# A change to a kernel

A Trainium2 kernel in raw Bass. Each change is traced through the code before it is run; then its result is given, and at the end why.

## The inputs

The reference program's inputs, by name, type and shape:

~~~text
L0_attn_x: float32 [4, 1024, 128]
L0_attn_W_qkv: float32 [384, 128]
L0_attn_W_out: float32 [128, 128]
L0_ffn_w_freq_real: float32 [128, 128]
L0_ffn_w_freq_imag: float32 [128, 128]
L0_ffn_bias: float32 [128]
L1_attn_Wq: float32 [8, 8]
L1_attn_Wk: float32 [8, 8]
L1_attn_Wv: float32 [8, 8]
L1_attn_Wu: float32 [128, 128]
L1_attn_bu: float32 [128]
L1_ffn_wg1: float32 [128, 32]
L1_ffn_bg1: float32 [32]
L1_ffn_wg2: float32 [32, 8]
L1_ffn_w_in: float32 [8, 128, 256]
L1_ffn_w_out: float32 [8, 256, 128]
~~~

## The kernel

This version passes the check below. Parts that the changes do not touch are left out, as marked.

~~~python
import numpy as np
import concourse.bass as bass
from concourse import mybir
from contextlib import ExitStack
FP32 = mybir.dt.float32
BF16 = mybir.dt.bfloat16
INT32 = mybir.dt.int32
ALU = mybir.AluOpType
ACT = mybir.ActivationFunctionType
AX = mybir.AxisListType
B, T, D = 4, 1024, 128
HEADS = 16
DH = D // HEADS
P = 128
TT = T // P
NT = B * TT
E, HID, G = 8, 256, 32
HJ = HID // P
EPS = 1e-5
SCALE = (DH ** -0.5, D ** -0.5)
GH = 4
GROUPS = HEADS // GH
PAIRS = GH // 2
ALL = B * GROUPS
GROUPS_ALL = 2 * ALL
# ... lines 26 to 33 left out
C_ID, C_COS, C_SIN, C_NSIN, C_MASK, C_HEAD, C_TIE, C_END = np.cumsum([0, P, P, P, P, 512, HEADS, 64])
BANK = 512
# ... lines 36 to 55 left out
        for p, k2, f2, col in pieces:
# ... lines 57 to 59 left out
PIECE_ENDS = [max(place(hh, kb, half)[0] for hh in range(GH)) for kb, half in PIECES]
# ... lines 61 to 72 left out
LINES = (
# ... lines 74 to 95 left out
    "uxxruruvxxuruuvvruuruvcrxuuuvOxuuHuvrurvxuxruurvcuurxvruuvruruuvruruuvruuuruvruuuwr",
    "uruvuvruuruvcruuuxxuuuvuHuOuuuvxvruruuvcuruurxvuruvurxuuvruruxruuurvruuvruw",
    "uxruvruvuruuvcruuruvOuruuvuruvuruvcuuHuvruruvuruuuvruruuuvruruuurvuruuwr",
    "uuvuruvruuvcruuurvOuruuvruxuruvuruvcxHuuvruruvuruuuvruruuuvruruuurvuruuwr",
    "uuvuruvruuvcruuurvOuruuvruuxxuuuvuvcHuruuvxruuvruuuvrxuruuvruuuruuruvxruwr",
    "uxuvruvuruxruvcruuurvuOuruuvruuvruuuvcruruuvHuvruruuvruuuruvruuuruvruruuw",
    "uruvuvruuruvcuruurvuOuruuvruuvruuuvcruruuvHuvruruuvruuuruvruuuruvruruuw",
# ... lines 103 to 109 stand in the diff
def preparation(layer, b):
    def halves(which):
        return [("project", layer, b, which, half) for half in (0, 1)]
    def split(which, step):
        return ("split", layer, b, which, step)
    steps = normalisation(2 * layer, b) + [("bias", 2, b)] * layer
    (q0, q1), (k0, k1), (v0, v1) = halves(0), halves(1), halves(2)
    stores = [("store", layer, b, which) for which in (0, 1)]
    if (layer, b) == (0, 0):
        return steps + [q0, q1, k0, k1] + [("part", which, step) for step in range(4) for which in (0, 1)] + stores + [v0, v1]
    return steps + [q0, q1, split(0, 0), k0, split(0, 1), k1, split(0, 2), v0, split(0, 3), v1, split(1, 0), split(1, 1),
                    stores[0], split(1, 2), split(1, 3), stores[1]]
def mixing(layer, b):
    return [("turn_att", layer, b, 0), ("turn_att", layer, b, 1), ("mix", layer, b)] + normalisation(1 + 2 * layer, b)
def steps_between():
    steps = []
    for b in range(B):
        steps += preparation(0, b)
    for b in range(B):
# ... lines 129 to 139 stand in the diff
        "u": [("unit", n, u) for n in range(GROUPS_ALL) for u in range(NU)],
        "r": [("score", n, s) for n in range(GROUPS_ALL) for s in range(len(SCORES))],
        "v": [("values", n, p) for n in range(GROUPS_ALL) for p in range(len(PIECES))],
        "H": [("shift", n) for n in range(GROUPS_ALL)],
        "O": [("out", n) for n in range(GROUPS_ALL)],
        "c": [("copy", n, half) for n in range(GROUPS_ALL) for half in (0, 1)],
        "w": [("rows", n) for n in range(GROUPS_ALL)],
# ... lines 147 to 152 left out
ORDER = whole_order()
RING = [x for x in ORDER if x[0] in ("score", "shift", "out", "mix", "ffn")]
RING_NUMBER = {item: number for number, item in enumerate(RING)}
IN_UNIT_BANKS = ("unit", "turn", "turn_att", "project", "gate", "logits")
UNIT_AT_ORDER = {item: number for number, item in enumerate(x for x in ORDER if x[0] in IN_UNIT_BANKS)}
# ... lines 158 to 164 left out
def at_norm(s, b):
    return NORM_NUMBER[s, b]
# ... lines 167 to 178 left out
        for bank in banks:
            latest[bank] = number + 1
    return out
RING_PLACES = ring_places()
# ... lines 183 to 189 left out
class Memory:
    def __init__(self, nc, ctx):
        def sb(name, shape, dt=FP32):
            return ctx.enter_context(nc.sbuf_tensor(name, shape, dt))
        self.x = sb("x", [P, NT, D])
        self.const = sb("const", [P, int(C_END)])
# ... lines 196 to 205 left out
        self.xn = sb("xn", [P, TT, D])
# ... lines 207 to 210 left out
        self.gate_g = sb("gate_g", [G, T])
        self.logits = sb("logits", [P, NT * E])
# ... lines 213 to 220 left out
        self.hidden = self.probs[:, 4:8, :]
        self.gate = self.probs[:, 8, :].rearrange("p (n c) -> p n c", c=NT * E)
        self.gate_pairs = self.probs[:, 0:4, :].rearrange("p n c -> p (n c)").rearrange("p (n i j) -> p n i j", n=2, j=E)
        self.xn_t_all = self.v[:, :, :].rearrange("p (b t) d -> p b (t d)", b=B)
# ... lines 225 to 232 left out
        self.w_in = sb("w_in", [P, E, HID])
        self.w_out = sb("w_out", [P, E, HJ, D])
        self.wg1 = sb("wg1", [P, G])
        self.bg1 = sb("bg1", [G, 1])
        self.wg2 = sb("wg2", [G, E])
        self.gate_col = sb("gate_col", [P, 3, NT])
        self.psum = ctx.enter_context(nc.psum_tensor("psum", [P, 8, BANK], FP32))
        self.q_dram = [nc.dram_tensor(f"q_split{n}", (HEADS, PARTS, DH, B * T), BF16, kind="Internal").ap() for n in (0, 1)]
        self.k_dram = [nc.dram_tensor(f"k_split{n}", (HEADS, PARTS, DH, B * T), BF16, kind="Internal").ap() for n in (0, 1)]
Q0, K0, V0, O0, Q1, K1, V1, O1, CIRC = range(9)
def past(count):
    return count + 1
# ... lines 245 to 251 stand in the diff
    loaded, head_loaded, repeated, made, used, half, ready = (
        sem(n) for n in ("setup_loaded", "setup_w8_loaded", "setup_w8_repeated", "setup_psum", "setup_evacuated",
                         "setup_half", "setup_ready"))
    x_loaded, own = sem("setup_x_loaded"), sem("setup_memset")
    with nc.Block() as block:
        @block.sync
        def _(sp):
            sp.dma_start(m.const[:, :], dram["consts"]).then_inc(loaded, 16)
            sp.dma_start(m.raw[:, 0:3, :], dram["L0_attn_W_qkv"].rearrange("(n o) c -> o n c", o=P)).then_inc(loaded, 16)
            sp.dma_start(m.raw[:, 3, :], dram["L0_attn_W_out"]).then_inc(loaded, 16)
            sp.dma_start(m.raw[:, 4, :], dram["L1_attn_Wu"]).then_inc(loaded, 16)
            sp.dma_start(m.raw[:, 5, :], dram["L0_ffn_w_freq_real"]).then_inc(loaded, 16)
            sp.dma_start(m.raw[:, 6, :], dram["L0_ffn_w_freq_imag"]).then_inc(loaded, 16)
            sp.dma_start(m.x[:, :, :], dram["L0_attn_x"].rearrange("b (t p) d -> p (b t) d", p=P)).then_inc(x_loaded, 16)
            for semaphore in phase_semaphores:
                sp.sem_inc(semaphore, 1)
            sp.wait_ge(x_loaded, 16)
        @block.scalar
        def _(act):
            for n, name in enumerate(("L1_attn_Wq", "L1_attn_Wk", "L1_attn_Wv")):
                act.dma_start(m.w8[:, n, :], dram[name]).then_inc(head_loaded, 16)
            act.dma_start(m.bias_ffn[:, :], dram["L0_ffn_bias"].rearrange("(a d) -> a d", a=1).broadcast_to([P, D])).then_inc(m.late_loaded, 16)
            act.dma_start(m.bias_u[:, :], dram["L1_attn_bu"].rearrange("(a d) -> a d", a=1).broadcast_to([P, D])).then_inc(m.late_loaded, 16)
            act.dma_start(m.wg1[:, :], dram["L1_ffn_wg1"]).then_inc(m.late_loaded, 16)
            act.dma_start(m.bg1[:, :], dram["L1_ffn_bg1"].rearrange("(g a) -> g a", a=1)).then_inc(m.late_loaded, 16)
            act.dma_start(m.wg2[:, :], dram["L1_ffn_wg2"]).then_inc(m.late_loaded, 16)
        @block.gpsimd
        def _(pool):
            nc.gpsimd.memset(m.vg[:, :, :, :, :], 0.0).then_inc(own, 1)
            nc.gpsimd.memset(m.block_max[:, :, :, :, :, :, :].rearrange("p n h e a i k -> p (n h e a i k)"), -3.0e38).then_inc(own, 1)
            k_words = m.k_rows[:, :, :, :].rearrange("p g h t -> p (g h t)").bitcast(FP32)
            pool.wait_ge(own, 2)
            for e in (0, 1):
                nc.gpsimd.memset(k_words[ROW_TILE * e + 32:ROW_TILE * (e + 1), :], TWO_ONES).then_inc(own, 1)
            pool.wait_ge(own, 4)
            nc.gpsimd.memset(m.vg[:, :, :, :, DH:DH + 1], 1.0).then_inc(own, 1)
            pool.wait_ge(own, 5)
        @block.vector
        def _(dve):
            dve.wait_ge(head_loaded, 3 * 16)
            for n in range(3):
                nc.vector.tensor_copy(m.w8r[:, n, :, :], m.w8[:, n, :].unsqueeze(1).broadcast_to([DH, HEADS, DH])).then_inc(repeated, 1)
            dve.wait_ge(loaded, 6 * 16)
            nc.vector.tensor_copy(m.ident_bf[:, :], ident).then_inc(ready, 1)
            nc.vector.tensor_copy(m.mask[:, :, :].rearrange("p a b -> p (a b)"), m.const[:, C_MASK:C_HEAD]).then_inc(ready, 1)
            dve.wait_ge(made, 1)
            nc.vector.tensor_copy(m.w[:, Q0:O0 + 1, :].rearrange("p a b -> p (a b)"), m.psum[:, 0, :]).then_inc(used, 1)
            dve.wait_ge(made, 2)
            for n in range(3):
                nc.vector.tensor_tensor(
                    m.w[:, Q1 + n, :].rearrange("p (h o) -> p h o", o=DH),
                    m.psum[:, 1, n * DH:(n + 1) * DH].unsqueeze(1).broadcast_to([P, HEADS, DH]),
                    m.const[:, C_HEAD:C_TIE].unsqueeze(2).broadcast_to([P, HEADS, DH]), ALU.mult).then_inc(used, 1)
            nc.vector.tensor_copy(m.w[:, O1, :], m.psum[:, 1, P:2 * P]).then_inc(used, 1)
            dve.wait_ge(made, 3)
            nc.vector.tensor_copy(m.dft[:, :, :].rearrange("p a b -> p (a b)"), m.psum[:, 2, 0:2 * P]).then_inc(half, 1)
            dve.wait_ge(made, 4)
            nc.vector.tensor_scalar(m.w[:, CIRC, :], m.psum[:, 3, 0:P], 1.0 / D, None, ALU.mult).then_inc(used, 1)
            dve.wait_ge(used, 6)
            dve.wait_ge(ready, 2)
        @block.tensor
        def _(pe):
            pe.wait_ge(loaded, 6 * 16)
            for n in range(4):
                last = nc.tensor.transpose(m.psum[:, 0, n * P:(n + 1) * P], m.raw[:, n, :], ident)
            last.then_inc(made, 1)
            pe.wait_ge(repeated, 3)
            for n in range(3):
                nc.tensor.matmul(m.psum[:, 1, n * DH:(n + 1) * DH], m.w8r[:, n, :, :].rearrange("o h c -> o (h c)"),
                                 ident[0:DH, 0:DH], start=True, stop=True)
            nc.tensor.transpose(m.psum[:, 1, P:2 * P], m.raw[:, 4, :], ident).then_inc(made, 1)
            real, imag = m.raw[:, 5, :], m.raw[:, 6, :]
            nc.tensor.matmul(m.psum[:, 2, 0:P], real, cos, start=True, stop=False)
            nc.tensor.matmul(m.psum[:, 2, 0:P], imag, sin, start=False, stop=True)
            nc.tensor.matmul(m.psum[:, 2, P:2 * P], imag, cos, start=True, stop=False)
            nc.tensor.matmul(m.psum[:, 2, P:2 * P], real, nsin, start=False, stop=True).then_inc(made, 1)
            pe.wait_ge(half, 1)
            nc.tensor.matmul(m.psum[:, 3, 0:P], m.dft[:, 0, :], cos, start=True, stop=False)
            nc.tensor.matmul(m.psum[:, 3, 0:P], m.dft[:, 1, :], nsin, start=False, stop=True).then_inc(made, 1)
# ... lines 331 to 341 stand in the diff
                    for d in (m.q_dram[layer], m.k_dram[layer]))
    for e in (0, 1):
        for first, count in ((0, 3), (3, 2), (5, 1)):
            at = ROW_TILE * e + first * DH
            engine.dma_start(m.q_rows[at:at + count * DH, g, :, :],
                             src_q[e, 0:count].rearrange("r d h t -> (r d) h t")).then_inc(rows_loaded[g], 16)
# ... lines 348 to 358 stand in the diff
        return slice(b * TT, (b + 1) * TT)
    def reciprocal_deviations(ops, engine, item):
        at, b = at_norm(*item[1:]), item[2]
        y, half, step = m.rstd[:, tokens(b)], m.newton[:, 1, :], m.newton[:, 2, :]
        ops.tensor_scalar(half, m.newton[:, 0, :], -0.5, None, ALU.mult).then_inc(polish, 1)
        ops.tensor_scalar(y, m.seed[:, at % 2, :].bitcast(FP32), SEED_SCALE, None, ALU.mult).then_inc(polish, 1)
        for n in range(NEWTON):
            engine.wait_ge(polish, past(POLISH * at + 4 * n + 2))
            ops.tensor_tensor(step, y, y, ALU.mult).then_inc(polish, 1)
            engine.wait_ge(polish, past(POLISH * at + 4 * n + 3))
            ops.tensor_tensor(step, step, half, ALU.mult).then_inc(polish, 1)
            engine.wait_ge(polish, past(POLISH * at + 4 * n + 4))
            ops.tensor_scalar(step, step, 1.5, None, ALU.add).then_inc(polish, 1)
            engine.wait_ge(polish, past(POLISH * at + 4 * n + 5))
            done = ops.tensor_tensor(y, y, step, ALU.mult)
            done.then_inc(polish if n + 1 < NEWTON else rstd_ready, 1)
    with nc.Block() as block:
        @block.sync
        def _(sp):
            for item in ORDER:
                kind = item[0]
                if kind == "store":
                    layer, b, which = item[1:]
                    if (layer, b) == (0, 0):
                        sp.wait_ge(cast_made, past(3 + which))
                        sp.wait_ge(rest_made, past(3 + which))
                    else:
                        sp.wait_ge(split_done, past(at_split(layer, b, which) + 1))
                    dest = (m.q_dram, m.k_dram)[which][layer].rearrange("h r d (b t) -> r b h d t", b=B)
                    heads, done = (slice(0, GH), first_stored) if (layer, b) == (0, 0) else (slice(0, HEADS), stored)
                    for part in range(PARTS):
                        sp.dma_start(dest[part, b, heads], m.parts[heads.start * DH:heads.stop * DH, which, part, :]).then_inc(done, 16)
                elif kind == "rows":
                    n = item[1]
                    if n == 0:
                        sp.wait_ge(first_stored, past(STORES))
                    else:
                        sp.wait_ge(stored, past(STORES * (n // GROUPS + 1)))
                    if n >= GROUPS:
                        sp.wait_ge(bank_filled, past(UNIT_AT_ORDER["unit", n - GROUPS, NU - 1] + 1))
                    load_rows(m, sp, n, rows_loaded)
                    if n == 0:
                        for which, dram_parts in enumerate((m.q_dram[0], m.k_dram[0])):
                            dest = dram_parts.rearrange("h r d (b t) -> r b h d t", b=B)
                            for part in range(PARTS):
                                sp.dma_start(dest[part, 0, GH:HEADS], m.parts[GH * DH:P, which, part, :]).then_inc(stored, 16)
                    if n == GROUPS:
                        sp.dma_start(m.w_in[:, :, :], dram["L1_ffn_w_in"].rearrange("e d h -> d e h")).then_inc(m.late_loaded, 16)
                        sp.dma_start(m.w_out[:, :, :, :], dram["L1_ffn_w_out"].rearrange("e (j h) d -> h e j d", h=P)).then_inc(m.late_loaded, 16)
                elif kind == "shift":
                    n = item[1]
                    sp.wait_ge(ring_read, past(RING_NUMBER[item] + 1))
                    for e in (0, 1):
# ... lines 412 to 417 stand in the diff
                sp.wait_ge(rows_loaded[g], past(ROW_LOADS * 2 * B))
            sp.wait_ge(m.late_loaded, (2 + 5) * 16)
        @block.tensor
        def _(pe):
            def rows_of(e, shifted):
                return slice(ROW_TILE * e, ROW_TILE * e + SHIFT_ROW + (SHIFT if shifted else 0))
            def ring_bank(item):
                bank, before = RING_PLACES[RING_NUMBER[item]]
                if before > 0:
                    pe.wait_ge(ring_read, past(before))
                return bank
            def unit_bank(item):
                number = UNIT_AT_ORDER[item]
                if number >= UNIT_DEPTH:
                    pe.wait_ge(bank_read, past(number - UNIT_DEPTH + 1))
                return UNIT_AT[number % UNIT_DEPTH]
            def scores(item):
# ... lines 435 to 440 left out
                for at, (pair, f, e) in enumerate(SCORES[s]):
                    col = 0
# ... lines 443 to 445 left out
                for col, at, pair, f, e, i, k0, w in sorted(pieces):
# ... lines 447 to 455 left out
                    done = nc.tensor.matmul(m.psum[:, bank, col:col + w], m.q_rows[rows_of(e, False), buf, pair, i * P:(i + 1) * P],
# ... lines 457 to 464 left out
            def outputs(item):
# ... lines 466 to 468 left out
                for t in range(TT):
                    done = nc.tensor.transpose(m.psum[:, bank + t // 4, t % 4 * P:(t % 4 + 1) * P],
                                               m.out_t[:, n % 2, t * P:(t + 1) * P], ident)
                done.then_inc(ring_filled, 1)
            def score_unit(item):
# ... lines 474 to 479 left out
                for pair, kb, half, col in PAIR_BANKS[u // 2]:
                    q0, w = queries(kb, half)
                    done = nc.tensor.matmul(m.psum[:, bank, col:col + w],
# ... lines 483 to 485 left out
            def values(item):
                n, piece = item[1:]
                kb, half = PIECES[piece]
                last = PIECE_ENDS[piece]
# ... lines 490 to 498 left out
                for hh in range(GH):
                    pb, col = place(hh, kb, half)
                    done = nc.tensor.matmul(
# ... lines 502 to 505 left out
            def turn(item, src):
                bank = unit_bank(item)
                for t in range(4):
                    done = nc.tensor.transpose(m.psum[:, bank, t * P:(t + 1) * P], src[:, 4 * item[3] + t, :], ident)
                done.then_inc(bank_filled, 1)
            def project(item):
# ... lines 512 to 515 left out
                if which < 2:
                    done = nc.tensor.matmul(m.psum[:, bank, :], weight, m.xn_t[:, half * BANK:(half + 1) * BANK], start=True, stop=True)
                else:
                    for t in range(4):
                        done = nc.tensor.matmul(m.psum[:, bank, t * P:(t + 1) * P], m.xn_t[:, half * BANK + t * P:half * BANK + (t + 1) * P],
                                                weight, start=True, stop=True)
                done.then_inc(bank_filled, 1)
            def project_tokens(item, src_t, weight):
                bank = ring_bank(item)
                for t in range(TT):
                    done = nc.tensor.matmul(m.psum[:, bank + t // 4, t % 4 * P:(t % 4 + 1) * P], src_t[:, t * P:(t + 1) * P],
                                            weight, start=True, stop=True)
                done.then_inc(ring_filled, 1)
            for item in ORDER:
# ... lines 530 to 554 left out
                elif kind == "ffn":
                    pe.wait_ge(bank_read, past(UNIT_AT_ORDER["turn", 1, item[1], 1] + 1))
                    project_tokens(item, m.xn_t, m.w[:, CIRC, :])
                elif kind == "gate":
                    b, half = item[1:]
                    pe.wait_ge(bank_read, past(UNIT_AT_ORDER["turn", 3, b, half] + 1))
                    bank = unit_bank(item)
                    nc.tensor.matmul(m.psum[0:G, bank, :], m.wg1[:, :], m.xn_t_all[:, b, half * BANK:(half + 1) * BANK],
                                     start=True, stop=True).then_inc(bank_filled, 1)
                elif kind == "logits":
                    b = item[1]
                    pe.wait_ge(bank_read, past(UNIT_AT_ORDER["gate", b, 1] + 1))
                    bank = unit_bank(item)
                    for t in range(TT):
# ... lines 569 to 574 stand in the diff
                number = UNIT_AT_ORDER[item]
                act.wait_ge(bank_filled, past(number + 1))
                nc.scalar.activation(out, m.psum[rows, UNIT_AT[number % UNIT_DEPTH], 0:columns], function, **more).then_inc(bank_read, 1)
            flat = m.probs[:, :, :].rearrange("p n c -> p (n c)")
            for index, item in enumerate(ORDER):
                kind = item[0]
                if kind == "unit":
                    n, u = item[1:]
                    if pieces_before_slot(n, u) > 0:
                        act.wait_ge(values_done, past(pieces_before_slot(n, u)))
                    at = (n * BANKS + u) % (2 * SLOTS) * BANK
                    evacuate(item, flat[:, at:at + BANK], ACT.Exp)
                elif kind == "copy":
                    n, half = item[1:]
                    act.wait_ge(values_done, past(NB * n + HALF_END[half] + 1))
# ... lines 590 to 609 left out
                elif kind == "project":
                    layer, b, which, half = item[1:]
                    if which < 2:
                        if (layer, b) == (0, 1):
                            act.wait_ge(rest_made, past(3 + which))
                        elif (layer, b) != (0, 0):
                            before = (layer * B + b - 1) // B, (b - 1) % B
                            act.wait_ge(split_done, past(at_split(*before, which) + 1))
                        evacuate(item, m.qk[:, which, half * BANK:(half + 1) * BANK], scale=(SCALE[layer], 1.0)[which])
                    else:
                        if layer == 1:
                            act.wait_ge(vg_ready, past(GROUPS * (b + 1)))
                        evacuate(item, m.v[:, tokens(b), :].rearrange("p t d -> p (t d)")[:, half * BANK:(half + 1) * BANK])
                elif kind == "part":
                    which, step = item[1:]
                    if step == 0:
                        act.wait_ge(bank_read, past(UNIT_AT_ORDER["project", 0, 0, which, 1] + 1))
                        nc.scalar.activation(m.parts[:, which, 0, :], m.qk[:, which, :], ACT.Copy).then_inc(cast_made, 1)
                    elif step == 2:
                        act.wait_ge(rest_made, past(which + 1))
                        nc.scalar.activation(m.parts[:, which, 1, :], m.qk[:, which, :], ACT.Copy).then_inc(cast_made, 1)
                elif kind == "gate":
                    b, half = item[1:]
                    if b > 0:
                        act.wait_ge(bank_filled, past(UNIT_AT_ORDER["logits", b - 1] + 1))
# ... lines 635 to 640 stand in the diff
            def lay_values(n):
                layer, b, g = n // ALL, n // GROUPS % B, n % GROUPS
                pool.wait_ge(bank_read, past(UNIT_AT_ORDER["project", layer, b, 2, 1] + 1))
                if n > 1:
                    pool.wait_ge(values_done, past(NB * (n - 1)))
                nc.gpsimd.tensor_copy(m.vg[:, n % 2, :, :, 0:DH], v[:, b, g]).then_inc(vg_ready, 1)
            split_steps = 0
            for index, item in enumerate(ORDER):
                kind = item[0]
                if kind == "unit":
# ... lines 651 to 657 left out
                    cols = masked_columns(pb)
# ... lines 659 to 672 left out
                elif kind == "norm" and not on_vector(*item[1:3]):
# ... lines 674 to 678 left out
                    for t in range(4 * half, 4 * half + 4):
                        n = b * TT + t
                        done = nc.gpsimd.tensor_scalar(m.xn[:, t, :], m.x[:, n, :], m.mv[:, n, 0:1], m.rstd[:, n:n + 1],
                                                       ALU.subtract, ALU.mult)
                    done.then_inc(normalised, 1)
                elif kind == "bias":
                    s, b = item[1:]
                    pool.wait_ge(normalised, past(2 * at_norm(s, b) + 2))
                    bias = (None, m.bias_ffn, m.bias_u)[s]
# ... lines 688 to 691 left out
                elif kind == "split":
                    layer, b, which, step = item[1:]
# ... lines 694 to 709 left out
        def _(dve):
# ... lines 711 to 739 left out
            def add(b, bank):
# ... lines 741 to 743 left out
            for index, item in enumerate(ORDER):
# ... lines 745 to 801 left out
                elif kind == "norm" and on_vector(*item[1:3]):
# ... lines 803 to 805 left out
                    if half == 0 and reader:
                        dve.wait_ge(bank_filled, past(UNIT_AT_ORDER[reader] + 1))
                    for t in range(4 * half, 4 * half + 4):
                        n = b * TT + t
                        done = nc.vector.tensor_scalar(m.xn[:, t, :], m.x[:, n, :], m.mv[:, n, 0:1], m.rstd[:, n:n + 1],
                                                       ALU.subtract, ALU.mult)
                    done.then_inc(normalised, 1)
                elif kind == "part":
                    which, step = item[1:]
                    if step == 1:
                        dve.wait_ge(cast_made, past(which + 1))
                        nc.vector.tensor_tensor(m.qk[:, which, :], m.qk[:, which, :], m.parts[:, which, 0, :], ALU.subtract).then_inc(rest_made, 1)
                    elif step == 3:
# ... lines 819 to 927 stand in the diff
            return ctx.enter_context(nc.semaphore(name))
        m = Memory(nc, ctx)
# ... lines 930 to 939 stand in the diff
    cos, sin = np.cos(angle), np.sin(angle)
    row = n[:, None] % ROW_TILE
    mask = np.concatenate([n[None, :] == row, n[None, :] == row + ROW_TILE,
                           np.where(n[None, :] > row, LOW, 0.0), np.where(n[None, :] > row + ROW_TILE, LOW, 0.0)], axis=1)
    head = (n[:, None] // DH == np.arange(HEADS)[None, :])
    e = np.arange(E)
    tie = np.broadcast_to((e[None, :] < e[:, None]).reshape(1, E * E), (P, E * E))
    return np.concatenate([np.eye(P), cos, sin, -sin, mask, head, tie], axis=1).astype(np.float32)
# ... lines 948 to 950 left out
def kernel(**inputs):
# ... lines 952 to 954 left out
    arrays, dram = {}, {}
    for name in INPUTS:
        a = np.ascontiguousarray(inputs[name])
        arrays[f"in_{name}"] = a
        dram[name] = nc.dram_tensor(f"in_{name}", a.shape, mybir.dt.from_np(a.dtype), kind="ExternalInput").ap()
    arrays["in_consts"] = constants()
    dram["consts"] = nc.dram_tensor("in_consts", arrays["in_consts"].shape, FP32, kind="ExternalInput").ap()
# ... lines 962 to 965 left out
~~~

## The check

Each version is built for the chip and then run in the instruction-level simulator with its race detector on. The run must end, and the outputs must be finite and agree with the reference within bounds. A version can fail by a data race, a semaphore race, a deadlock, NaN or inf, wrong values, a read of memory that it has not written, or a refusal by the build. The simulator fills memory that was never written with NaN and refuses most reads of bytes that still belong to an earlier tile.

## Change 1, to the kernel above

~~~diff
--- before.py
+++ after.py
@@ -103,7 +103,7 @@
     "uruvuvruuruvcuruurvuOuruuvruxruuuvruvcruxuvHruuruvruuvruuuruvruruuurvuruuwr",
     "uuvuruvruuvcruuurvOuruuvruuxxuuuvuvcHuruuvxruuvruuuvrxuruuvruuuruuruvxrur",
     "uxuvruvuruxruvcruuurvuOuruuvruuvruuuvcuuuvHuvuuuvuuuuvuuuuvuuu",
-    "uuvuvuuvcuuuvOuuuvvuuuvcuuuvuuuuvuuuuvuuuuvuuuuvuuuxxvvvcOxxxxxxxxxxxxxxxxxxx",
+    "uuvuvuuvcuuuvOuuuvvuuuvcuuuvuuuuvuuuuvuuuuvuuuuvuuuxxvvvcOxxxxxxxxxxxxxx",
 )
 def normalisation(s, b):
     return [("stats", s, b), ("rstd", s, b), ("norm", s, b, 0), ("norm", s, b, 1), ("turn", s, b, 0), ("turn", s, b, 1)]
@@ -129,11 +129,10 @@
         steps += mixing(0, b) + [("bias", 1, b), ("ffn", b)] + preparation(1, b)
     for b in range(B - 1):
         steps += mixing(1, b)
-    last = mixing(1, B - 1)
-    hidden = [[("gate", b, 0), ("gate", b, 1)] for b in range(B)]
-    logits = [("logits", b) for b in range(B)]
-    steps += hidden[0] + last[:7] + [logits[0]] + hidden[1] + [logits[1]] + hidden[2] + last[7:]
-    steps += [logits[2]] + hidden[3] + [logits[3]]
+    last = mixing(1, B - 1)[:-2]
+    hidden = [[("gate", b, 0), ("gate", b, 1)] for b in range(B - 1)]
+    logits = [("logits", b) for b in range(B - 1)]
+    steps += hidden[0] + last + [logits[0]] + hidden[1] + [logits[1]] + hidden[2] + [logits[2]]
     return steps
 def whole_order():
     streams = {
@@ -245,7 +244,6 @@
 def stand(engine, semaphore, value, passed):
     engine.wait_ge(semaphore, past(value))
     engine.sem_inc(passed, 1)
-EXPERT_SEMAPHORES = ("logits_moved", "gate_exp", "gate_step", "hidden_made", "gelu_done", "expert_made", "mixed", "stored")
 def setup(nc, m, dram, sem, phase_semaphores):
     ident = m.const[:, C_ID:C_COS]
     cos, sin, nsin = (m.const[:, c:c + P] for c in (C_COS, C_SIN, C_NSIN))
@@ -331,11 +329,17 @@
 SEMAPHORES = ("ring_filled", "ring_read", "shift_ready", "shift_loaded", "rows_loaded0", "rows_loaded1", "rows_loaded2",
               "rows_loaded3", "bank_filled", "bank_read", "masked", "values_done", "vg_ready", "out_copied", "den_ready",
               "max_step", "ln_step", "rstd_ready", "normalised", "biased", "cast_made", "rest_made",
-              "split_step", "split_done", "stored", "seed_made", "polish", "first_stored")
+              "split_step", "split_done", "stored", "seed_made", "polish", "first_stored",
+              "late_filled", "late_read", "logits_moved", "gate_exp", "gate_step", "gates_made", "hidden_made", "gelu_done",
+              "expert_made", "mixed", "out_stored")
 ROW_LOADS = 2 * (3 + len(K_PART)) * 16
 NEWTON = 3
 POLISH = 4 * NEWTON + 1
 SEED_SCALE = 2.0 ** -65 / 1.485
+GELUS = E * HJ
+LATE_TURN, LATE_GATE, LATE_LOGITS = 3, 4, 5
+LATE = B - 1
+LATE_STEPS = {LATE_TURN: 2, LATE_GATE: 4, LATE_LOGITS: 5}
 def load_rows(m, engine, n, rows_loaded):
     layer, b, g = n // ALL, n // GROUPS % B, n % GROUPS
     src_q, src_k = (d.rearrange("(g h e) r d (b t) -> g b e r d h t", h=PAIRS, e=2, b=B)[g, b]
@@ -348,11 +352,13 @@
         for block, part in enumerate(K_PART):
             at = ROW_TILE * e + block * DH
             engine.dma_start(m.k_rows[at:at + DH, g, :, :], src_k[e, part]).then_inc(rows_loaded[g], 16)
-def pipeline(nc, m, dram, sems):
+def pipeline(nc, m, dram, out, sems):
     ring_filled, ring_read, shift_ready, shift_loaded = sems[0:4]
     rows_loaded = sems[4:4 + GROUPS]
     (bank_filled, bank_read, masked, values_done, vg_ready, out_copied, den_ready, max_step, ln_step,
-     rstd_ready, normalised, biased, cast_made, rest_made, split_step, split_done, stored, seed_made, polish, first_stored) = sems[4 + GROUPS:]
+     rstd_ready, normalised, biased, cast_made, rest_made, split_step, split_done, stored, seed_made, polish, first_stored,
+     late_filled, late_read, logits_moved, gate_exp, gate_step, gates_made, hidden_made, gelu_done,
+     expert_made, mixed, out_stored) = sems[4 + GROUPS:]
     NB = len(PIECES)
     ident = m.const[:, C_ID:C_COS]
     def tokens(b):
@@ -412,6 +418,11 @@
                         dst = m.q_rows[ROW_TILE * e + SHIFT_ROW:ROW_TILE * e + SHIFT_ROW + SHIFT, n % GROUPS, :, :]
                         sp.dma_start(dst.rearrange("s h (i t) -> s (h i) t", t=P),
                                      m.shift_t[32 * e:32 * e + 32, :]).then_inc(shift_loaded, 16)
+            with sp.Fori(0, B) as b:
+                sp.wait_ge(mixed, past(E * b + E))
+                sp.dma_start(out.rearrange("b (t p) d -> b p t d", p=P)[b],
+                             m.x[:, :, :].rearrange("p (b t) d -> p b t d", b=B)[:, b]).then_inc(out_stored, 16)
+            sp.wait_ge(out_stored, past(16 * B))
             sp.wait_ge(stored, past(STORES * 2 * B))
             sp.wait_ge(shift_loaded, past(32 * GROUPS_ALL))
             for g in range(GROUPS):
@@ -569,6 +580,69 @@
                         done = nc.tensor.matmul(m.psum[:, bank, t * E:(t + 1) * E], m.gate_g[:, t * P:(t + 1) * P], m.wg2[:, :],
                                                 start=True, stop=True)
                     done.then_inc(bank_filled, 1)
+            def hidden(b, e):
+                for j in range(HJ):
+                    pe.wait_ge(gelu_done, past(GELUS * b + HJ * (e - 1) + j + 1))
+                    hidden_half(b, e, j)
+            def hidden_half(b, e, j):
+                for half in (0, 1):
+                    done = nc.tensor.matmul(m.psum[:, 2 * j + half, :], m.w_in[:, e % E, j * P:(j + 1) * P],
+                                            m.xn_t_all[:, b + e // E, half * BANK:(half + 1) * BANK], start=True, stop=True)
+                done.then_inc(hidden_made, 1)
+            def expert(b, e):
+                bank = 4 + 2 * (e % 2)
+                pe.wait_ge(gelu_done, past(GELUS * b + HJ * (e + 1)))
+                for t in range(TT):
+                    for j in range(HJ):
+                        done = nc.tensor.matmul(m.psum[:, bank + t // 4, (t % 4) * P:(t % 4 + 1) * P],
+                                                m.hidden[:, 2 * (e % 2) + j, t * P:(t + 1) * P], m.w_out[:, e, j, :],
+                                                start=(j == 0), stop=(j == HJ - 1))
+                done.then_inc(expert_made, 1)
+            def pair_of(e):
+                pe.wait_ge(mixed, past(e - 1))
+                return 4 + 2 * (e % 2)
+            pe.wait_ge(bank_read, past(len(UNIT_AT_ORDER)))
+            pe.wait_ge(out_copied, past(2 * GROUPS_ALL))
+            pe.wait_ge(ring_read, past(len(RING)))
+            pe.wait_ge(m.late_loaded, (2 + 5) * 16)
+            for j in range(HJ):
+                hidden_half(0, 0, j)
+            for e in range(E):
+                if e == LATE_TURN:
+                    pe.wait_ge(normalised, past(2 * at_norm(3, LATE) + 2))
+                    bank = pair_of(e)
+                    for half in (0, 1):
+                        for t in range(4):
+                            done = nc.tensor.transpose(m.psum[:, bank + half, t * P:(t + 1) * P], m.xn[:, 4 * half + t, :], ident)
+                        done.then_inc(late_filled, 1)
+                elif e == LATE_GATE:
+                    pe.wait_ge(late_read, past(2))
+                    bank = pair_of(e)
+                    for half in (0, 1):
+                        nc.tensor.matmul(m.psum[0:G, bank + half, :], m.wg1[:, :], m.xn_t_all[:, LATE, half * BANK:(half + 1) * BANK],
+                                         start=True, stop=True).then_inc(late_filled, 1)
+                elif e == LATE_LOGITS:
+                    pe.wait_ge(late_read, past(4))
+                    bank = pair_of(e)
+                    for t in range(TT):
+                        done = nc.tensor.matmul(m.psum[:, bank, t * E:(t + 1) * E], m.gate_g[:, t * P:(t + 1) * P], m.wg2[:, :],
+                                                start=True, stop=True)
+                    done.then_inc(late_filled, 1)
+                hidden(0, e + 1)
+                if e in LATE_STEPS:
+                    pe.wait_ge(late_read, past(LATE_STEPS[e]))
+                if e > 1:
+                    pe.wait_ge(mixed, past(e - 1))
+                expert(0, e)
+            def one_batch(b, last):
+                for e in range(E):
+                    if not (last and e == E - 1):
+                        hidden(b, e + 1)
+                    pe.wait_ge(mixed, past(E * b + e - 1))
+                    expert(b, e)
+            with pe.Fori(1, B - 1) as b:
+                one_batch(b, False)
+            one_batch(B - 1, True)
         @block.scalar
         def _(act):
             def evacuate(item, out, function=ACT.Copy, rows=slice(0, P), columns=BANK, **more):
@@ -635,6 +709,48 @@
                     evacuate(item, m.gate_g[:, half * BANK:(half + 1) * BANK], ACT.Gelu, rows=slice(0, G), bias=m.bg1[:, :])
                 elif kind == "logits":
                     evacuate(item, m.logits[:, item[1] * TT * E:(item[1] + 1) * TT * E], columns=TT * E)
+            def gelu(b, e):
+                for j in range(HJ):
+                    act.wait_ge(hidden_made, past(GELUS * b + HJ * e + j + 1))
+                    nc.scalar.activation(m.hidden[:, 2 * (e % 2) + j, :], m.psum[:, 2 * j:2 * j + 2, :].rearrange("p a b -> p (a b)"),
+                                         ACT.Gelu).then_inc(gelu_done, 1)
+            def exponentials(first, last, turn):
+                act.wait_ge(logits_moved, past(turn + 1))
+                cols = slice(first * TT * E, last * TT * E)
+                nc.scalar.activation(m.gate[:, 1, cols], m.gate[:, 0, cols], ACT.Exp).then_inc(gate_exp, 1)
+            act.wait_ge(values_done, past(NB * GROUPS_ALL))
+            gelu(0, 0)
+            for e in range(E):
+                bank = 4 + 2 * (e % 2)
+                if e == LATE_TURN:
+                    act.wait_ge(vg_ready, past(GROUPS_ALL))
+                    for half in (0, 1):
+                        act.wait_ge(late_filled, past(half + 1))
+                        nc.scalar.activation(m.xn_t_all[:, LATE, half * BANK:(half + 1) * BANK], m.psum[:, bank + half, :],
+                                             ACT.Copy).then_inc(late_read, 1)
+                elif e == LATE_GATE:
+                    for half in (0, 1):
+                        act.wait_ge(late_filled, past(half + 3))
+                        nc.scalar.activation(m.gate_g[:, half * BANK:(half + 1) * BANK], m.psum[0:G, bank + half, :], ACT.Gelu,
+                                             bias=m.bg1[:, :]).then_inc(late_read, 1)
+                elif e == LATE_LOGITS:
+                    act.wait_ge(late_filled, past(5))
+                    nc.scalar.activation(m.logits[:, LATE * TT * E:B * TT * E], m.psum[:, bank, 0:TT * E], ACT.Copy).then_inc(late_read, 1)
+                elif e == E - 1:
+                    exponentials(LATE, B, 1)
+                if e > 0:
+                    act.wait_ge(expert_made, past(e))
+                gelu(0, e + 1)
+                if e == 0:
+                    exponentials(0, LATE, 0)
+            def one_batch(b, last):
+                for e in range(E):
+                    if not (last and e == E - 1):
+                        act.wait_ge(expert_made, past(E * b + e))
+                        gelu(b, e + 1)
+            with act.Fori(1, B - 1) as b:
+                one_batch(b, False)
+            one_batch(B - 1, True)
         @block.gpsimd
         def _(pool):
             v = m.v[:, :, :].rearrange("p (b t) (g h d) -> p b g t h d", b=B, g=GROUPS, h=GH)
@@ -819,109 +935,72 @@
                         dve.wait_ge(cast_made, past(3 + which))
                         nc.vector.tensor_tensor(m.parts[:, which, 2, :], m.qk[:, which, :], m.parts[:, which, 1, :],
                                                 ALU.subtract).then_inc(rest_made, 1)
-def experts(nc, m, out, sems):
-    logits_moved, gate_exp, gate_step, hidden_made, gelu_done, expert_made, mixed, stored = sems
-    GELUS = E * HJ
-    gate = m.gate
-    def over_batches(engine, body):
-        with engine.Fori(0, B - 1) as b:
-            body(b, False)
-        body(B - 1, True)
-    with nc.Block() as block:
-        @block.tensor
-        def _(pe):
-            def hidden(b, e):
-                for j in range(HJ):
-                    if e > 0:
-                        pe.wait_ge(gelu_done, past(GELUS * b + HJ * (e - 1) + j + 1))
-                    for half in (0, 1):
-                        last = nc.tensor.matmul(m.psum[:, 2 * j + half, :], m.w_in[:, e % E, j * P:(j + 1) * P],
-                                                m.xn_t_all[:, b + e // E, half * BANK:(half + 1) * BANK], start=True, stop=True)
-                    last.then_inc(hidden_made, 1)
-            def expert(b, e):
+            xt = m.x[:, :, :].rearrange("p (b t) d -> p b t d", b=B)
+            top = m.gate[:, 3, :].rearrange("p (b t e) -> p b t e", b=B, e=E)
+            gate_steps = 0
+            def by_tile(n, first, last):
+                return m.gate[:, n, first * TT * E:last * TT * E].rearrange("p (t e) -> p t e", e=E)
+            def column(n, first, last):
+                return m.gate_col[:, n, first * TT:last * TT]
+            def over(first, last, n):
+                return column(n, first, last).unsqueeze(2).broadcast_to([P, (last - first) * TT, E])
+            def move_logits(first, last, step):
+                logits = m.logits[:, first * TT * E:last * TT * E].rearrange("p (t e) -> p t e", e=E)
+                nc.vector.tensor_reduce(column(0, first, last), logits, axis=AX.X, op=ALU.max).then_inc(gate_step, 1)
+                dve.wait_ge(gate_step, past(step + 1))
+                nc.vector.tensor_tensor(by_tile(0, first, last), logits, over(first, last, 0), ALU.subtract).then_inc(logits_moved, 1)
+            def pick_gates(first, last, turn, step):
+                n = (last - first) * TT
+                flat = slice(first * TT * E, last * TT * E)
+                dve.wait_ge(gate_exp, past(turn + 1))
+                nc.vector.tensor_reduce(column(1, first, last), by_tile(1, first, last), axis=AX.X, op=ALU.add).then_inc(gate_step, 1)
+                dve.wait_ge(gate_step, past(step + 1))
+                nc.vector.reciprocal(column(2, first, last), column(1, first, last)).then_inc(gate_step, 1)
+                dve.wait_ge(gate_step, past(step + 2))
+                nc.vector.tensor_tensor(by_tile(2, first, last), by_tile(1, first, last), over(first, last, 2), ALU.mult).then_inc(gate_step, 1)
+                dve.wait_ge(gate_step, past(step + 3))
+                one = by_tile(2, first, last).unsqueeze(3).broadcast_to([P, n, E, E])
+                other = by_tile(2, first, last).unsqueeze(2).broadcast_to([P, n, E, E])
+                pairs = [m.gate_pairs[:, k, flat, :].rearrange("p (t i) j -> p t i j", i=E) for k in (0, 1)]
+                flat_pairs = [m.gate_pairs[:, k, flat, :].rearrange("p (t i) j -> p t (i j)", i=E) for k in (0, 1)]
+                lower = m.const[:, C_TIE:C_TIE + E * E].unsqueeze(1).broadcast_to([P, n, E * E])
+                nc.vector.tensor_tensor(pairs[0], other, one, ALU.is_gt).then_inc(gate_step, 1)
+                nc.vector.tensor_tensor(pairs[1], other, one, ALU.is_equal).then_inc(gate_step, 1)
+                dve.wait_ge(gate_step, past(step + 5))
+                nc.vector.tensor_tensor(flat_pairs[1], flat_pairs[1], lower, ALU.mult).then_inc(gate_step, 1)
+                dve.wait_ge(gate_step, past(step + 6))
+                nc.vector.tensor_tensor(flat_pairs[0], flat_pairs[0], flat_pairs[1], ALU.add).then_inc(gate_step, 1)
+                dve.wait_ge(gate_step, past(step + 7))
+                nc.vector.tensor_reduce(m.gate[:, 0, flat], m.gate_pairs[:, 0, flat, :], axis=AX.X, op=ALU.add).then_inc(gate_step, 1)
+                dve.wait_ge(gate_step, past(step + 8))
+                nc.vector.scalar_tensor_tensor(m.gate[:, 3, flat], m.gate[:, 0, flat], 2.0, m.gate[:, 2, flat],
+                                               ALU.is_lt, ALU.mult).then_inc(gates_made, 1)
+            def combine(b, e):
+                dve.wait_ge(expert_made, past(E * b + e + 1))
                 bank = 4 + 2 * (e % 2)
-                pe.wait_ge(gelu_done, past(GELUS * b + HJ * (e + 1)))
-                pe.wait_ge(logits_moved, past(1))
-                pe.wait_ge(mixed, past(E * b + e))
                 for t in range(TT):
-                    for j in range(HJ):
-                        last = nc.tensor.matmul(m.psum[:, bank + t // 4, (t % 4) * P:(t % 4 + 1) * P],
-                                                m.hidden[:, 2 * (e % 2) + j, t * P:(t + 1) * P], m.w_out[:, e, j, :],
-                                                start=(j == 0), stop=(j == HJ - 1))
-                last.then_inc(expert_made, 1)
-            hidden(0, 0)
-            def body(b, last):
+                    done = nc.vector.scalar_tensor_tensor(
+                        xt[:, b, t, :], m.psum[:, bank + t // 4, (t % 4) * P:(t % 4 + 1) * P],
+                        top[:, b, t, e:e + 1], xt[:, b, t, :], ALU.mult, ALU.add)
+                done.then_inc(mixed, 1)
+            dve.wait_ge(values_done, past(NB * GROUPS_ALL))
+            dve.wait_ge(bank_read, past(len(UNIT_AT_ORDER)))
+            move_logits(0, LATE, 0)
+            pick_gates(0, LATE, 0, 1)
+            dve.wait_ge(gates_made, past(1))
+            for e in range(E):
+                if e > 0:
+                    dve.wait_ge(mixed, past(e))
+                combine(0, e)
+                if e == LATE_LOGITS:
+                    dve.wait_ge(late_read, past(5))
+                    move_logits(LATE, B, 9)
+            pick_gates(LATE, B, 1, 10)
+            dve.wait_ge(gates_made, past(2))
+            with dve.Fori(1, B) as b:
                 for e in range(E):
-                    if not (last and e == E - 1):
-                        hidden(b, e + 1)
-                    expert(b, e)
-            over_batches(pe, body)
-        @block.scalar
-        def _(act):
-            def gelu(b, e):
-                for j in range(HJ):
-                    act.wait_ge(hidden_made, past(GELUS * b + HJ * e + j + 1))
-                    if e > 0:
-                        act.wait_ge(expert_made, past(E * b + e - 1))
-                    nc.scalar.activation(m.hidden[:, 2 * (e % 2) + j, :], m.psum[:, 2 * j:2 * j + 2, :].rearrange("p a b -> p (a b)"),
-                                         ACT.Gelu).then_inc(gelu_done, 1)
-            act.wait_ge(logits_moved, past(1))
-            nc.scalar.activation(gate[:, 1, :], gate[:, 0, :], ACT.Exp).then_inc(gate_exp, 1)
-            gelu(0, 0)
-            def body(b, last):
-                for e in range(E):
-                    if not (last and e == E - 1):
-                        gelu(b, e + 1)
-            over_batches(act, body)
-        @block.vector
-        def _(dve):
-            xt = m.x[:, :, :].rearrange("p (b t) d -> p b t d", b=B)
-            top = gate[:, 3, :].rearrange("p (b t e) -> p b t e", b=B, e=E)
-            steps = [0]
-            def step(instruction):
-                steps[0] += 1
-                instruction.then_inc(gate_step, 1)
-                dve.wait_ge(gate_step, past(steps[0]))
-            def by_tile(ap):
-                return ap.rearrange("p (t e) -> p t e", e=E)
-            def over(col):
-                return col.unsqueeze(2).broadcast_to([P, NT, E])
-            logits = by_tile(m.logits[:, :])
-            step(nc.vector.tensor_reduce(m.gate_col[:, 0, :], logits, axis=AX.X, op=ALU.max))
-            nc.vector.tensor_tensor(by_tile(gate[:, 0, :]), logits, over(m.gate_col[:, 0, :]), ALU.subtract).then_inc(logits_moved, 1)
-            dve.wait_ge(gate_exp, past(1))
-            step(nc.vector.tensor_reduce(m.gate_col[:, 1, :], by_tile(gate[:, 1, :]), axis=AX.X, op=ALU.add))
-            step(nc.vector.reciprocal(m.gate_col[:, 2, :], m.gate_col[:, 1, :]))
-            step(nc.vector.tensor_tensor(by_tile(gate[:, 2, :]), by_tile(gate[:, 1, :]), over(m.gate_col[:, 2, :]), ALU.mult))
-            one = by_tile(gate[:, 2, :]).unsqueeze(3).broadcast_to([P, NT, E, E])
-            other = by_tile(gate[:, 2, :]).unsqueeze(2).broadcast_to([P, NT, E, E])
-            pairs = [m.gate_pairs[:, n, :, :].rearrange("p (t i) j -> p t i j", i=E) for n in (0, 1)]
-            flat_pairs = [m.gate_pairs[:, n, :, :].rearrange("p (t i) j -> p t (i j)", i=E) for n in (0, 1)]
-            before = m.const[:, C_TIE:C_TIE + E * E].unsqueeze(1).broadcast_to([P, NT, E * E])
-            nc.vector.tensor_tensor(pairs[0], other, one, ALU.is_gt).then_inc(gate_step, 1)
-            steps[0] += 1
-            step(nc.vector.tensor_tensor(pairs[1], other, one, ALU.is_equal))
-            step(nc.vector.tensor_tensor(flat_pairs[1], flat_pairs[1], before, ALU.mult))
-            step(nc.vector.tensor_tensor(flat_pairs[0], flat_pairs[0], flat_pairs[1], ALU.add))
-            step(nc.vector.tensor_reduce(gate[:, 0, :], m.gate_pairs[:, 0, :, :], axis=AX.X, op=ALU.add))
-            nc.vector.scalar_tensor_tensor(gate[:, 3, :], gate[:, 0, :], 2.0, gate[:, 2, :], ALU.is_lt, ALU.mult).then_inc(mixed, 1)
-            with dve.Fori(0, B) as b:
-                for e in range(E):
-                    dve.wait_ge(expert_made, past(E * b + e + 1))
-                    dve.wait_ge(mixed, past(E * b + e + 1))
-                    bank = 4 + 2 * (e % 2)
-                    for t in range(TT):
-                        last = nc.vector.scalar_tensor_tensor(
-                            xt[:, b, t, :], m.psum[:, bank + t // 4, (t % 4) * P:(t % 4 + 1) * P],
-                            top[:, b, t, e:e + 1], xt[:, b, t, :], ALU.mult, ALU.add)
-                    last.then_inc(mixed, 1)
-        @block.sync
-        def _(sp):
-            with sp.Fori(0, B) as b:
-                sp.wait_ge(mixed, past(E * b + E + 1))
-                sp.dma_start(out.rearrange("b (t p) d -> b p t d", p=P)[b],
-                             m.x[:, :, :].rearrange("p (b t) d -> p b t d", b=B)[:, b]).then_inc(stored, 16)
-            sp.wait_ge(stored, past(16 * B))
+                    dve.wait_ge(mixed, past(E * b + e))
+                    combine(b, e)
 def preln_two_layers(nc, dram, out):
     with ExitStack() as ctx:
         def sem(name):
@@ -930,10 +1009,8 @@
         m.passed = sem("passed")
         m.late_loaded = sem("late_loaded")
         flow = [sem(f"flow_{name}") for name in SEMAPHORES]
-        moe = [sem(f"moe_{name}") for name in EXPERT_SEMAPHORES]
-        setup(nc, m, dram, sem, flow + moe)
-        pipeline(nc, m, dram, flow)
-        experts(nc, m, out, moe)
+        setup(nc, m, dram, sem, flow)
+        pipeline(nc, m, dram, out, flow)
 def constants():
     n = np.arange(P)
     angle = 2.0 * np.pi * ((n[:, None] * n[None, :]) % P) / P
~~~

### Trace

1. Hunks in order.
- `LINES`: the last line ends in fewer `x`.
- `steps_between`: drops the two turns of norm (3, 3), the gates of batch 3 and `logits` 3.
- `EXPERT_SEMAPHORES` goes; its names, plus `late_filled`, `late_read`, `gates_made` and `out_stored`, join `SEMAPHORES`. New constants are `GELUS`, `LATE*` and `LATE_STEPS`.
- `pipeline` takes `out` and unpacks the new semaphores.
- SP: stores of `m.x` move in, waiting on `mixed`.
- PE: expert loop on banks 0-7, with late transposes, gate and logits at e = 3, 4, 5.
- ACT: gelus, late evacuations, two exponentials.
- DVE: gating in two column ranges, then combines. `experts` and its block are gone.

2. Order counts. `mixing` has 2 + 1 + 6 = 9 entries, and `[:-2]` drops both `turn` entries. With two gates and one logits, five steps leave. The tail of `x` falls from 19 to 14, also five. `UNIT_AT_ORDER` loses the same five items, and `len(UNIT_AT_ORDER)` follows. Printed lookups of `("turn", 3, b, half)` and `("gate", b, 1)` are made only for items in `ORDER`, so b stays at most 2.

3. Semaphore start. `past` adds one. `setup` receives `flow`, now holding all of these, and does `sp.sem_inc(semaphore, 1)` on each. The list and the unpacking agree: both end with late_filled, late_read, logits_moved, gate_exp, gate_step, gates_made, hidden_made, gelu_done, expert_made, mixed, out_stored. `late_loaded` stays outside and is waited for without `past`.

4. The old block boundary separated attention from experts. What replaces it for PSUM? PE waits for `bank_read` in full, `out_copied` 2*GROUPS_ALL and `ring_read` len(RING). These cover the unit banks, the value banks and the ring. The `out_copied` increments are among left-out lines, but the count equals the number of `copy` items, two per group. Only then does `hidden_half(0, 0, j)` write banks 0-3. Nothing printed touches banks 4-7 before the first expert.

5. What replaces it for SBUF? `m.hidden` is `probs` 4-7, the gate table is row 8, and pairs are rows 0-3. ACT waits `values_done` past(NB * GROUPS_ALL) before `gelu(0, 0)`, and DVE waits the same before its first gate write. So every value matmul has read its probabilities. The three uses are disjoint rows.

6. `xn_t_all` lies over `m.v`. Could the late copy into batch 3 overwrite values still needed? ACT first waits `vg_ready` past(GROUPS_ALL), one increment per `lay_values`, whose copy is the reader of `v`. Closed. The later reader `hidden(2, 8)` uses `b + e // E` = 3, long after PE waited `late_read` 2 at e = 3.

7. Late turn, e = 3. PE waits `normalised` 2*at_norm(3,3)+2, then `pair_of(3)` waits `mixed` 2: experts 0 and 1 combined, so banks 6-7 are free. Each half is four transposes into one bank and one `late_filled`. ACT copies after 1 and 2. PE waits `late_read` 2 before `expert(0, 3)` writes those banks. Norm (3, 3) is the last norm, so the wait needs the final count and no later increment can meet it.

8. Late gate, e = 4: `mixed` 3 means expert 2 is read, so banks 4-5 are free. PE reads `xn_t_all` after `late_read` 2. ACT overwrites `gate_g`, whose old reader is `logits` 2; PE passed the full `bank_read` before filling 3, so that reader ended. Late logits, e = 5: `late_read` 4 gives a complete `gate_g`, `mixed` 4 frees bank 6, and `late_read` 5 precedes `expert(0, 5)`. GpSimd is in none of these PSUM accesses.

9. Expert buffers. `gelu(0, e+1)` waits `expert_made` e, so experts 0..e-1 have run; the reader of the reused hidden pair is expert e-1. At e = 7, `gelu(0, 8)` reuses pair 0, last read by expert 6; `expert_made` 7 covers it. In batch 1, e = 0: `gelu(1, 1)` waits 8, covering expert (0, 7). `hidden(b, e+1)` waits `gelu_done` GELUS*b + HJ*e + j + 1, the gelu that emptied banks 2j and 2j+1. For b = 1, e = 0 that is 17 and 18, the first two gelus of batch 1.

10. Expert output banks. `expert(b, e)` waits `mixed` E*b + e - 1. At b = 1, e = 0 this is 7: expert (0, 6), last on banks 4-5, is combined. At b = 3, e = 7 it is 30, so (3, 5) is combined. For e = 0, 1 of batch 0 nothing earlier holds the banks after step 4.

11. DVE gate counts. `move_logits(0, LATE, 0)` brings `gate_step` to 1. In `pick_gates` with step 1: reduce 2 (wait 2), reciprocal 3 (3), multiply 4 (4), two compares 6 (6), multiply 7 (7), add 8 (8), reduce 9 (9). The last instruction increments `gates_made`. Then `move_logits` with 9 reaches 10 and `pick_gates` with 10 ends at 18. Every same-engine read after a write is waited for, which matters because the Trainium skill, VectorE page, says the DRAIN does not make such a read safe.

12. Columns. The first round covers 0:192, batches 0-2, the second 192:256. `combine(0, e)` uses batch 0 after `gates_made` 1; batch 3 comes after `gates_made` 2. Exp of round one waits `logits_moved` 1, and round two waits 2. The reduce that overwrites gate row 0 follows `gate_exp`, hence the exponential's read.

13. Does anything wait in a circle? ACT does gelu 0, gelu 1, then `exponentials(0, LATE, 0)`; DVE's move needs only `bank_read` and `values_done`, so it gets through. PE's late turn needs `mixed` 2, which needs experts 0 and 1 and that exponential, all before ACT's `late_filled` wait. At ACT e = 7, `logits_moved` 2 needs `combine(0, 5)`, which needs expert 5 and gelu 5, issued at e = 4. DVE's `late_read` 5 is satisfied before expert 5. After `combine(0, 7)`, `pick_gates` waits for that exponential, which expects nothing more of DVE. Closed.

14. Combines and x. `dve.wait_ge(mixed, past(e))` orders successive updates of `xt[:, 0]`; the loop uses E*b + e. Batch 0's norm reader finished through turn, gate and `bank_read`. Batch 3's norm reader finished through `normalised`, the late turn and expert 3, before DVE reaches batch 3. SP stores batch b after `mixed` E*b + E; the old +1 for the gate's own increment went, since that now counts in `gates_made`.

15. Weights: PE waits `late_loaded` 7*16 before `w_in`, `w_out`, and ACT's late `bg1` read follows through `late_filled`. New operands reuse existing tensors; no space is added.

16. Weighing: no fault was found. The riskiest new access is the late copy and its PSUM banks interleaved with experts 3 to 5; `vg_ready` past(GROUPS_ALL), `pair_of` and `LATE_STEPS` close it. What remains is left-out increment sites such as `out_copied`. The forecast is a pass.

Verdict before the run: it passes the check (chance of passing: 85 in 100).

### Result

The version passed the check.

## Why change 1 passed

A near version failed with a data race:

~~~text
PsumBankConflict: PSUM bank conflict (core 0): Activation READ(psum) and the earlier PE WRITE(psum) both use PSUM bank 6, partitions 0-31, and nothing orders them: the earlier instruction is PE instruction #6932 and engine Activation is only synchronized with PE instructions through #6920.
Prior Instruction I-10611 :  PE Matmult out=[dt.float32@psum_set+3200:[[4096, 128], [1, 128]]] in=[dt.float32@w_out_set+896:[[2048, 128], [1, 128]], dt.float32@probs_set+7296:[[12288, 128], [1, 128]]] start_tensor_calc=False stop_tensor_calc=True tile_size=(128, 128) tile_position=(0, 0) 
[cut]
~~~

From that version to this one:

~~~diff
--- before.py
+++ after.py
@@ -340,4 +340,5 @@
 LATE_TURN, LATE_GATE, LATE_LOGITS = 3, 4, 5
 LATE = B - 1
+LATE_STEPS = {LATE_TURN: 2, LATE_GATE: 4, LATE_LOGITS: 5}
 def load_rows(m, engine, n, rows_loaded):
     layer, b, g = n // ALL, n // GROUPS % B, n % GROUPS
@@ -629,6 +630,6 @@
                     done.then_inc(late_filled, 1)
                 hidden(0, e + 1)
-                if e == LATE_LOGITS:
-                    pe.wait_ge(late_read, past(5))
+                if e in LATE_STEPS:
+                    pe.wait_ge(late_read, past(LATE_STEPS[e]))
                 if e > 1:
                     pe.wait_ge(mixed, past(e - 1))
~~~

The easiest place to break is bank reuse at e = 3. PE transposes into banks 6 and 7, ACT copies them out, then `expert(0, 3)` writes the same pair. `expert` waits only for `gelu_done` 8, and ACT issues those gelus before the late copies; `mixed` 2 speaks of expert 1. `pe.wait_ge(late_read, past(LATE_STEPS[e]))` with 2 supplies the missing order. At e = 4 the value 4 does the same for banks 4 and 5.

The near version waited only `if e == LATE_LOGITS`. Its message decodes to e = 3: `w_out_set+896` is e = 3, j = 1; `psum_set+3200` is bank 6, t = 1; `probs_set+7296` is hidden row 3. If instructions are numbered consecutively, counting back from #6932 gives four expert matmuls, four of `hidden(0, 4)` and eight transposes, so #6920 ends half 0. The Activation read is therefore likely the half 0 copy, released by `late_filled` 1.

The deciding rule is on the Trainium skill's PSUM page and in the message: two engines on one bank and quadrant must be ordered. On a chip a collision raises an error and spoils data; the near version there is not run. The missing wait at e = 4 would leave the same gap, not run.

The trace in hindsight. The forecast was right. Step 7 decided it: "PE waits `late_read` 2 before `expert(0, 3)` writes those banks". Step 1 is inexact on one name: `stored` already stood in `SEMAPHORES`, and `out_stored` takes the place of the experts' one. Step 8 is thin: for e = 4 it never says that `late_read` 4 precedes `expert(0, 4)` on banks 4 and 5; step 1 only lists `LATE_STEPS`, and step 16 only says that it closes the access. The recounted numbers hold: 192 columns, `gate_step` 10 and 18, `mixed` 7 and 30, `gelu_done` 17 and 18. Step 4 rested on left-out `out_copied` and `ring_read` increments, and step 6 on left-out calls of `lay_values`; the pass settles both for the simulator.

To carry over. When extra work borrows PSUM banks inside a rotating loop, check that the next regular writer waits for the borrowed work's reader at every borrowed step, not only for the previous regular reader or at the last borrowed step.
